# A change to a kernel

A Trainium2 kernel in raw Bass. Each change is traced through the code before it is run; then its result is given, and at the end why.

## The inputs

The reference program's inputs, by name, type and shape:

~~~text
x: float32 [3125, 128]
src: int32 [50000]
dst: int32 [50000]
edge_attr_4: float32 [50000, 4]
L0_gnn_enc_W: float32 [4, 128]
L0_gnn_enc_b: float32 [128]
L0_gnn_eW1: float32 [384, 256]
L0_gnn_eb1: float32 [256]
L0_gnn_eW2: float32 [256, 128]
L0_gnn_eb2: float32 [128]
L0_gnn_eg: float32 [128]
L0_gnn_ebeta: float32 [128]
L0_gnn_nW1: float32 [256, 256]
L0_gnn_nb1: float32 [256]
L0_gnn_nW2: float32 [256, 128]
L0_gnn_nb2: float32 [128]
L0_gnn_ng: float32 [128]
L0_gnn_nbeta: float32 [128]
~~~

## The kernel

This version passes the check below. Parts that the changes do not touch are left out, as marked.

~~~python
from contextlib import ExitStack
import concourse.bass as bass
from concourse import mybir
F32, F16, F8, I32 = mybir.dt.float32, mybir.dt.float16, mybir.dt.float8e4, mybir.dt.int32
ALU = mybir.AluOpType
ACT = mybir.ActivationFunctionType
AX = mybir.AxisListType
ds = bass.ds
P = 128
N, E = 3125, 50000
D, H, RAW, STEPS, EPS = 128, 256, 4, 4, 1e-5
TPG = 4
GE = TPG * P
G1 = -(-E // GE)
NT = -(-N // P)
NPAD = NT * P
# ... lines 17 to 19 left out
CH = 5
NCH = NT // CH
CW = CH * P
EP, EC = 125, 400
R = 4
R8 = 8
RE = 8
HOLD = 2
BIAS_ACT = True
R12 = 12
LAG = 4
EARLY = 4
SHIFTS = (16, 24, 32, 40, 48)
HALF_N = P // 2
# ... lines 34 to 44 stand in the diff
        def sb(name, shape, dt):
            return ctx.enter_context(nc.sbuf_tensor(name, shape, dt))
        def sem(name):
            return ctx.enter_context(nc.semaphore(name))
        def dram(name, shape, dt):
            return nc.dram_tensor(name, shape, dt, kind="Internal").ap()
        node_tables = dram("node_tables", [2, NPAD, 2 * H], F16)
        p_table, q_table = node_tables[0, :, :], node_tables[1, :, :]
        matrices = dram("matrices", [G2, P, GE // 2], F32)
        state = dram("state", [G2, P, TPG * 2 * D], F16)
# ... lines 55 to 62 stand in the diff
        idx_all = sb("idx_all", [P, G2, TPG], I32)
        rel_all = sb("rel_all", [P, TPG, P], F32)
# ... lines 65 to 69 left out
        part_cmp = sb("part_cmp", [P, 1], F32)
# ... lines 71 to 82 left out
        w_pq = sb("w_pq", [P, 2, H], F32)
# ... lines 84 to 87 left out
        p_bias = sb("p_bias", [P, H], F16)
# ... lines 89 to 91 left out
        beta_sum = sb("beta_sum", [P, 1], F32)
        ones16 = sb("ones16", [P, P], F16)
        ident16 = sb("ident16", [P, P], F16)
        ident32 = sb("ident32", [P, P], F32)
        node_iota = sb("node_iota", [P, P], F16)
# ... lines 97 to 102 stand in the diff
            a = cut[0]
            cut[0] += words
            assert cut[0] <= ARENA, cut[0]
            v = arena[:, a:a + words]
            return v if dt == F32 else v.bitcast(dt)
# ... lines 108 to 112 left out
        gu = [take(GE) for _ in range(R)]
        e_new = [take(GE) for _ in range(R)]
        rows_at = cut[0]
# ... lines 116 to 126 stand in the diff
        xf = [take(CW).rearrange("p (t f) -> p t f", t=CH) for _ in range(2)]
        stn = [take(8) for _ in range(2)]
# ... lines 129 to 136 left out
        cut[0] = 0
        pq = [take(2 * H, F16).rearrange("p (k s e) -> p k s e", s=2, k=2) for _ in range(CH)]
        cut[0] = rows_at
# ... lines 140 to 142 left out
        cut[0] = q_at
        un = take(CW).rearrange("p (t f) -> p t f", t=CH)
        cut[0] = 0
# ... lines 146 to 155 left out
        cut[0] = SCRATCH
# ... lines 157 to 159 left out
        s_int = take(GE, I32)
        rel16 = take(GE // 2, F16)
# ... lines 162 to 168 stand in the diff
        def gtake(words, dt=F32):
            a = gcut[0]
# ... lines 171 to 195 left out
        psum = ctx.enter_context(nc.psum_tensor("psum", [P, 8, 512], F32))
        def ps_h(k):
            return psum[:, 2 * k:2 * k + 2, :]
        def ps_v(k):
            return psum[:, 4 + k, :]
# ... lines 201 to 206 stand in the diff
            def __init__(self, prefix):
# ... lines 208 to 212 left out
        SU = Sems("setup")
        GS = Sems("general")
        Z = Sems("init")
        ES = Sems("edge")
        ND = Sems("node")
        fenced = sem("fenced")
        phase = sem("phase")
# ... lines 220 to 222 left out
        def fence(eng):
            eng.sem_inc(fenced, 1)
# ... lines 225 to 239 left out
        def setup_sp(sp):
            def load(dst, src, name="w"):
                sp.dma_start(dst, src).then_inc(SU(name), 16)
# ... lines 243 to 255 left out
            load(ng_row[:, :], ng.partition_broadcast(P), "w")
            load(nbeta_row[:, :], nbeta.partition_broadcast(P), "w")
# ... lines 258 to 263 stand in the diff
            sp.wait_ge(SU("zeroed"), 1)
# ... lines 265 to 271 stand in the diff
            load(x0_all[0:N - whole * P, whole, :], x_in[whole * P:N, :], "x")
            sp.wait_ge(SU("flag"), 1)
# ... lines 274 to 284 stand in the diff
            sp.wait_ge(SU("cols"), 4)
# ... lines 286 to 292 stand in the diff
            sp.dma_start(g_attr[0:EP, :, :], attr_in.rearrange("(p e) w -> p e w", p=EP).bitcast(I32)).then_inc(GS("in"), 16)
# ... lines 294 to 299 left out
            sp.sem_inc(GS("ready"), 1)
            sp.wait_ge(GS("sorted"), 1)
            sp.dma_start(g_all, records.rearrange("(g e) w -> g e w", e=GE)).then_inc(GS("back"), 16)
            sp.wait_ge(GS("attr"), 1)
            sp.dma_start(attr_p.rearrange("(g e) w -> g e w", e=GE).bitcast(I32), g_attr2).then_inc(GS("attr_out"), 16)
            sp.wait_ge(GS("attr_out"), 16)
        def setup_pool(pool):
# ... lines 307 to 309 left out
            pool.memset(ones16[:, :], 1.0).then_inc(SU("const"), 1)
            pool.memset(ident32[:, :], 0.0).then_inc(SU("ident"), 1)
# ... lines 312 to 324 left out
        def general_pool(pool):
# ... lines 326 to 331 left out
            def column_pair(j):
                for k in range(2):
                    if later(j):
                        pool.wait_ge(GS(f"put{k}"), 16 * j)
                    pool.tensor_copy(g_stage[k], g_rec[:, ds(2 * j + k, 1), :].rearrange("p a w -> p (a w)")).then_inc(GS("staged"), 1)
                    pool.tensor_copy(g_spos[k], g_pos[:, ds(2 * j + k, 1)]).then_inc(GS("staged"), 1)
# ... lines 338 to 346 left out
            pool.sem_inc(GS("sorted"), 1)
        def setup_dve(dve):
            chain = SU("dve")
            n = [0]
            def done(i):
                i.then_inc(chain, 1)
# ... lines 353 to 363 stand in the diff
            done(dve.memset(wide_col[:, :], 0.0))
# ... lines 365 to 386 left out
            dve.sem_inc(SU("width"), 1)
# ... lines 388 to 423 left out
            dve.tensor_copy(rel_all[:, :, 0:G2], psum[:, 2, :].rearrange("p (t g) -> p t g", t=TPG)[:, :, 0:G2]).then_inc(SU("cols"), 1)
# ... lines 425 to 428 left out
            dve.tensor_copy(win[0:1, 0:G2], psum[0:1, 0, 128:128 + G2]).then_inc(SU("cols"), 1)
            dve.tensor_scalar(half_win[0:1, :, 0:G2], psum[0:1, 0, 2 * P:4 * P].rearrange("a (h g) -> a h g", h=2)[:, :, 0:G2], 2.0, None, ALU.mult).then_inc(SU("cols"), 1)
# ... lines 431 to 437 left out
            enc = enc_bd[:, :, :].rearrange("a t f -> a (t f)")
# ... lines 439 to 474 left out
            def done(i):
                i.then_inc(c, 1)
                n[0] += 1
                dve.wait_ge(c, n[0])
# ... lines 479 to 512 left out
            dve.tensor_copy(g_attr2, g_all[:, :, 2:2 + RAW]).then_inc(GS("attr"), 1)
# ... lines 514 to 543 left out
        class Groups:
            U = R
            def __init__(self, S, lo, hi):
                self.S, self.lo, self.hi = S, lo, hi
            def loop(self, eng, body, back, ahead):
                U = self.U
# ... lines 550 to 571 left out
            def ring(self, g):
                return 16 * (g // R + 1)
# ... lines 574 to 585 left out
                def store_matrices(g):
                    if g not in here:
                        return
                    sp.wait_ge(S("oht"), count(g))
                    sp.wait_ge(S("oh"), count(g))
                    sp.dma_start(matrices[g, :, :], both0[g % R]).then_inc(S(f"oh{g % R}"), 16)
# ... lines 592 to 619 left out
                def turn(g):
                    if g not in here:
                        return
                    pe.wait_ge(S(f"at{g % R}"), ring(g))
                    if g - 2 in here:
                        pe.wait_ge(S("atlo"), count(g - 2))
                    pe.transpose(psum[0:TPG * RAW + 1, g % 2, 0:P], at_in[g % R], ident32[:, :]).then_inc(S("atT"), 1)
                def encode(g):
                    if g not in here:
                        return
                    pe.wait_ge(S("atlo"), count(g))
                    if g - 2 in here:
                        pe.wait_ge(S("enc"), count(g - 2))
                    pe.matmul(psum[:, 2 + g % 2, :], at16[g % 2][0:96, :], enc16[:, :],
                              start=True, stop=True).then_inc(S("encm"), 1)
# ... lines 635 to 672 left out
                def turned(g):
                    if g not in here:
                        return
                    act.wait_ge(S("atT"), count(g))
                    if g - 2 in here:
                        act.wait_ge(S("encm"), count(g - 2))
                    for row in (0, 32):
                        x = act.copy(at16[g % 2][row:row + TPG * RAW + 1, :], psum[0:TPG * RAW + 1, g % 2, 0:P])
                    x.then_inc(S("atc"), 1)
                def silu(g):
                    if g not in here:
                        return
                    act.wait_ge(S("encm"), count(g))
                    if g - R in here:
                        act.wait_ge(S("lo"), count(g - R))
                    act.activation(e0[g % R], psum[:, 2 + g % 2, :], ACT.Silu).then_inc(S("enc"), 1)
                def high(g):
                    if g not in here:
                        return
                    k = g % R
                    act.wait_ge(S("enc"), count(g))
                    if g - R in here:
                        act.wait_ge(S(f"st{k}"), ring(g - R))
                    act.copy(st0[k][:, 0, :], e0[k]).then_inc(S("hi"), 1)
# ... lines 697 to 718 left out
            def pool(self, pool):
                S, here, count = self.S, self.here, self.count
                for g in here:
                    k = g % R
                    pool.wait_ge(S("hi"), count(g))
                    pool.tensor_tensor(st0[k][:, 1, :], e0[k], st0[k][:, 0, :], ALU.subtract).then_inc(S("lo"), 1)
# ... lines 725 to 737 left out
                    dve.tensor_scalar(oht0[k], rel_b[k], part_cmp[:, :], None, ALU.is_equal, saturate=False).then_inc(S("oht"), 1)
# ... lines 739 to 773 left out
        I1, I2 = Init(Z, 0, G1, True), Init(Z, G1, G2, False)
        class Edge(Groups):
# ... lines 776 to 781 left out
            def ring(self, s, i, off, r=R):
                return s * len(range(off % r, self.per_step, r)) + i * (self.U // r) + off // r + 1
# ... lines 784 to 849 left out
            def pe_parts(self, pe, s):
                S, U = self.S, self.U
# ... lines 852 to 932 left out
            def act_parts(self, act, s):
                S, U = self.S, self.U
                c = lambda i, off: s * self.per_step + U * i + off + 1
                def silu(i, off):
                    if not self.has(i, off):
                        return
                    k2 = off % 2
                    act.wait_ge(S("h"), c(i, off))
                    if self.has(i, off - 2):
                        act.wait_ge(S("v"), c(i, off - 2))
                    act.activation(hh[k2], ps_h(k2), ACT.Silu).then_inc(S("hh"), 1)
                    act.activation(ps_h(k2), ps_h(k2), ACT.Silu).then_inc(S("h32"), 1)
# ... lines 945 to 958 left out
                def turned(i, off):
                    if not self.has(i, off):
                        return
                    k2 = off % 2
                    act.wait_ge(S("transposed"), c(i, off))
                    if self.has(i, off - 2):
                        act.wait_ge(S("h"), c(i, off - 2))
                    act.copy(eT[k2], ps_t[:, :].rearrange("c (k e) -> c k e", k=2)).then_inc(S("eT"), 1)
# ... lines 967 to 989 left out
            def dve_slots(self, dve, s):
                S, U = self.S, self.U
                c = lambda i, off: s * self.per_step + U * i + off + 1
                def low(i, off):
                    if not self.has(i, off):
                        return
                    k2 = off % 2
                    dve.wait_ge(S("hh"), c(i, off))
                    dve.wait_ge(S("h32"), c(i, off))
                    if self.has(i, off - 2):
                        dve.wait_ge(S("v"), c(i, off - 2))
                    dve.scalar_tensor_tensor(hl[k2], ps_h(k2), 1.0, hh[k2], ALU.mult, ALU.subtract).then_inc(S("hl"), 1)
# ... lines 1002 to 1056 left out
                    dve.tensor_tensor(agg[:, ds(w, P)], agg[:, ds(w, P)], ps_a[:, 0:P], ALU.add).then_inc(S("added"), 1)
# ... lines 1058 to 1083 left out
            def dve(self, dve, s):
                slot = self.dve_slots(dve, s)
                def body(i):
                    for j in range(self.U):
                        slot(i, j)
                self.loop(dve, body, back=LAG + 3, ahead=0)
        class Fast:
            def __init__(self, S):
                self.S = S
            def ring(self, n, r=R):
                return n // r + 1
            def gathered(self, n):
# ... lines 1096 to 1118 stand in the diff
                                     q_table.rearrange("n (s e) -> (n s) e", s=2)[ds(w, P), :]).then_inc(S(f"q{k}"), 16)
                def store(n):
                    sp.wait_ge(S("el"), n + 1)
# ... lines 1122 to 1135 stand in the diff
                        load_matrices(n)
                node(sp, s)
            def pool(self, pool, s):
                S = self.S
# ... lines 1140 to 1145 stand in the diff
                    for t in range(TPG):
                        if t == HOLD and n > R:
# ... lines 1148 to 1152 left out
            def pe(self, pe, s, node):
                S = self.S
                first, last = s * G1, (s + 1) * G1 - 1
# ... lines 1156 to 1162 stand in the diff
                    fence(pe)
                    for half in range(2):
# ... lines 1165 to 1170 left out
                    for t in range(TPG):
                        for half in range(2):
                            for p in range(2):
                                x = pe.matmul(ps_h(k2)[:, half, t * P:(t + 1) * P],
# ... lines 1175 to 1181 stand in the diff
                            x = pe.matmul(ps_h(k2)[:, half, :], w[:, cols], turned_in[n % RE][:, p, :],
                                          start=False, stop=w is w1_lo, skip_group_check=True)
                    x.then_inc(S("h"), 1)
                def output(n):
                    k2 = n % 2
                    if BIAS_ACT and n - first >= 2:
                        pe.wait_ge(S("seed"), n - 2 * s - 1)
                    else:
                        if n >= 2:
                            pe.wait_ge(S("gu"), n - 1)
                        pe.matmul(ps_v(k2), ones16[:, :], v_bias[:, :], start=True, stop=False, skip_group_check=True)
                    pe.wait_ge(S("hl"), n + 1)
                    for t in range(TPG):
                        for half in range(2):
# ... lines 1196 to 1199 left out
                def turn_back(n):
# ... lines 1201 to 1208 left out
                    x.then_inc(S("turned"), 1)
                def node_sums(n):
                    if n < first:
                        return
# ... lines 1213 to 1231 stand in the diff
                turn_back(last - 3)
                node_sums(last - 6)
# ... lines 1234 to 1239 left out
                pe.wait_ge(S("gu"), last + 1)
# ... lines 1241 to 1250 left out
                pe.wait_ge(S("added"), last + 1)
# ... lines 1252 to 1259 left out
            def act(self, act, s, node):
                S = self.S
                first, last = s * G1, (s + 1) * G1 - 1
                def silu(n):
                    k2 = n % 2
                    act.wait_ge(S("h"), n + 1)
                    if n >= 2:
                        act.wait_ge(S("v"), n - 1)
                    act.activation(hh[k2], ps_h(k2), ACT.Silu).then_inc(S("hh"), 1)
                    act.activation(ps_h(k2), ps_h(k2), ACT.Silu).then_inc(S("h32"), 1)
                def seed(n):
                    if not BIAS_ACT or n - first < 2:
                        return
                    act.wait_ge(S("gu"), n - 1)
                    act.copy(ps_v(n % 2).rearrange("p (t f) -> p t f", t=TPG),
                             v_row[:, :].unsqueeze(1).to_broadcast([P, TPG, D])).then_inc(S("seed"), 1)
                def squares(n):
                    k2, pair = n % 2, n // 2 % 2
# ... lines 1278 to 1287 left out
                def high(n):
# ... lines 1289 to 1292 left out
                    if n >= R:
                        act.wait_ge(S("sum"), n - R + 1)
                        if n - R < (STEPS - 1) * G1:
# ... lines 1296 to 1307 stand in the diff
                high(last - 3)
                node_hidden(1)
# ... lines 1310 to 1327 left out
            def dve(self, dve, s, node):
                S = self.S
                first, last = s * G1, (s + 1) * G1 - 1
                def here(n):
                    return first <= n <= last
                def low(n):
# ... lines 1334 to 1360 left out
                def scale(n, t):
# ... lines 1362 to 1364 left out
                    if t == 0:
                        dve.wait_ge(S("newton"), self.newton_base(n) + NEWTON_OPS)
                        dve.wait_ge(S("gu"), n + 1)
                        dve.wait_ge(S("turned"), n + 1)
# ... lines 1369 to 1374 left out
                def low_new(n):
# ... lines 1376 to 1379 left out
                    dve.scalar_tensor_tensor(st_out[k][:, 1, :], e_new[k], 1.0, st_out[k][:, 0, :],
                                             ALU.mult, ALU.subtract).then_inc(S("el"), 1)
# ... lines 1382 to 1384 left out
                def add_window(n, w):
                    if not here(n):
                        return
# ... lines 1388 to 1396 stand in the diff
                        add_window(n - LAG - 3, w)
# ... lines 1398 to 1405 left out
                    else:
# ... lines 1407 to 1410 left out
                        for t in range(TPG):
                            scale(n - LAG, t)
                        gains(n - 1)
# ... lines 1414 to 1419 stand in the diff
                        shift(SHIFTS.index(g))
                    if g - 4 in SHIFTS and node.final:
                        add_root(SHIFTS.index(g - 4))
                update(0, nothing)
                for g in range(G1 + 4, G1 + 6):
                    slot(first + g)
# ... lines 1426 to 1431 stand in the diff
                    last_norm(1)
                    update(3, nothing)
# ... lines 1434 to 1448 left out
        S1, S2 = Edge(ES, 0, G1, G2), Edge(ES, G1, G2, G2)
        F1 = Fast(ES)
        HALF = CW // 2
# ... lines 1452 to 1458 left out
        class Node:
# ... lines 1460 to 1470 left out
            def pe(self, pe, s):
                self.schedule(*self.pe_parts(pe, s))
            def act(self, act, s):
                hidden, output, tables, normalise = self.act_parts(act, s)
                self.schedule(hidden, output, lambda c: (tables(c), normalise(c)))
# ... lines 1476 to 1499 left out
            def pe_parts(self, pe, s):
                S = self.S
                def hidden(c):
# ... lines 1503 to 1505 left out
                    for j, (half, m) in enumerate(QUARTERS):
                        if 4 * c + j >= 2:
                            pe.wait_ge(S("act1"), 4 * a + j - 1)
                        cols = slice(c * CW + half * HALF, c * CW + (half + 1) * HALF)
# ... lines 1510 to 1512 left out
                def output(c, after):
# ... lines 1514 to 1518 left out
                    for t in range(CH):
                        pe.wait_ge(S("act1"), 4 * a + (2 if t < 2 else 4))
                        pe.matmul(ps_u(t), ones16[:, :], u_bias[:, :], start=True, stop=False, skip_group_check=True)
                        for k in range(2):
                            x = pe.matmul(ps_u(t), hN[c % 2][:, k, t * P:(t + 1) * P], nw2[:, k, :], start=False, stop=k == 1,
                                          skip_group_check=True)
# ... lines 1525 to 1552 left out
            def act_parts(self, act, s):
# ... lines 1554 to 1577 left out
                def tables(c):
# ... lines 1579 to 1581 left out
                    for part, tiles in enumerate((CH - 1, 1)):
                        act.wait_ge(S("xTp"), 2 * b + part + 1)
                        first = c * CW + part * (CH - 1) * P
# ... lines 1585 to 1601 left out
            def dve_parts(self, dve, s):
# ... lines 1603 to 1630 left out
                def last_norm(c):
# ... lines 1632 to 1634 left out
                    def done(n, x):
                        x.then_inc(S("final"), 1)
                        dve.wait_ge(S("final"), steps + n)
# ... lines 1638 to 1649 left out
                    dve.scalar_tensor_tensor(nmf[c % 2], bag[:, :, 0:1].rearrange("p t s -> p (t s)"), -1.0, nvf[c % 2],
                                             ALU.mult, ALU.mult).then_inc(S("centre"), 1)
                def low(c, t):
                    if not self.tables or c < 0:
                        return
                    _, b = self.counts(s, c)
                    dve.wait_ge(S("phi"), CH * b + t + 1)
                    dve.tensor_tensor(pq[t][:, :, 1, :], ps_p(t).rearrange("p (k h) -> p k h", k=2),
                                      pq[t][:, :, 0, :], ALU.subtract).then_inc(S("plo"), 1)
                return update, low, last_norm, shift, add_root
            def dve(self, dve, s):
                update, low, last_norm, shift, add_root = self.dve_parts(dve, s)
# ... lines 1662 to 1670 left out
        node_mid = Node(ND, True, True, False)
        node_end = Node(ND, True, False, True)
        def general_or_not(eng, then, otherwise=lambda: None):
            with eng.If(eng.value_load(flag[0:1, 0:1], min_val=0, max_val=1) > 0):
                then()
# ... lines 1676 to 1682 stand in the diff
            dve.wait_ge(k, s * 5 + 2)
            n = [s * 5 + 2]
            def done(i):
                i.then_inc(k, 1)
# ... lines 1687 to 1695 stand in the diff
                begin(eng, s)
                edges(eng, s)
                end_phase()
                eng.wait_ge(phase, 3 + 3 * s + 1)
# ... lines 1700 to 1702 left out
                eng.wait_ge(phase, 3 + 3 * s + 2)
# ... lines 1704 to 1709 stand in the diff
            if looped:
# ... lines 1711 to 1719 left out
        def _(sp):
# ... lines 1721 to 1774 stand in the diff
def kernel(**inputs):
# ... lines 1776 to 1780 left out
    arrays, args = {}, []
    for name in _INS:
        a = _np.ascontiguousarray(inputs[name])
# ... lines 1784 to 1789 stand in the diff
~~~

## The check

Each version is built for the chip and then run in the instruction-level simulator with its race detector on. The run must end, and the outputs must be finite and agree with the reference within bounds. A version can fail by a data race, a semaphore race, a deadlock, NaN or inf, wrong values, a read of memory that it has not written, or a refusal by the build. The simulator fills memory that was never written with NaN and refuses most reads of bytes that still belong to an earlier tile.

## Change 1, to the kernel above

~~~diff
--- before.py
+++ after.py
@@ -34,11 +34,11 @@
 HALF_E = GE // 2
 SORT = 15616
 SCRATCH = SORT + GE * 12
-ARENA = SCRATCH + 4400
+ARENA = SCRATCH + 5440
 RSQRT_SEED = float(0x5F3759DF)
 NEWTON = 3
 NEWTON_OPS = 2 + 3 * NEWTON
-def build_program(nc, x_in, src_in, dst_in, attr_in, enc_W, enc_b, eW1, eb1, eW2, eb2, eg, ebeta,
+def build_program(nc, attr_t, x_in, src_in, dst_in, attr_in, enc_W, enc_b, eW1, eb1, eW2, eb2, eg, ebeta,
                   nW1, nb1, nW2, nb2, ng, nbeta, out):
     ctx = ExitStack()
     with ctx:
@@ -55,8 +55,8 @@
         rel_rows = dram("rel_rows", [G2, GE], F16)
         attr_p = dram("attr_p", [G2 * GE, RAW], F32)
         records = dram("records", [G2 * GE, 8], I32)
-        agg = sb("agg", [P, NPAD], F32)
-        degree = sb("degree", [P, NPAD], F32)
+        agg_deg = sb("agg_deg", [P, 2, NPAD], F32)
+        agg, degree = agg_deg[:, 0, :], agg_deg[:, 1, :]
         x0_all = sb("x0_all", [P, NT, D], F32)
         x_all = sb("x_all", [P, NT, D], F32)
         xT_all = sb("xT_all", [P, NPAD], F32)
@@ -97,6 +97,7 @@
         part_iota = sb("part_iota", [P, 1], F32)
         enc_bd = sb("enc_bd", [TPG * RAW + 1, TPG, D], F32)
         enc16 = sb("enc16", [3 * 32, TPG * D], F16)
+        enc5 = sb("enc5", [RAW + 1, D], F32)
         arena = sb("arena", [P, ARENA], F32)
         cut = [0]
         def take(words, dt=F32):
@@ -116,11 +117,16 @@
         rows = [take(TPG * H, F16).rearrange("p (t c) -> p t c", t=TPG) for _ in range(R)]
         q_at = cut[0]
         q_win = [take(H, F16) for _ in range(R)]
+        eT_at = cut[0]
         eT = [take(GE, F16).rearrange("p (k e) -> p k e", k=2) for _ in range(2)]
+        cut[0] = eT_at
         turned_in = st_in
         both = [take(GE // 2) for _ in range(R12)]
         oh = [x[:, 0:GE // 4].bitcast(F8) for x in both]
         oht = [x[:, GE // 4:GE // 2].bitcast(F8) for x in both]
+        at5 = [take(GE) for _ in range(R)]
+        rel_w = [take(GE // 2, F16) for _ in range(R)]
+        e0f = [take(GE) for _ in range(2)]
         nv = [take(2 * TPG) for _ in range(2)]
         rs = [take(2 * TPG) for _ in range(2)]
         nt = [take(2 * TPG) for _ in range(2)]
@@ -162,7 +168,6 @@
         tmpw = take(GE)
         tmpv = take(GE)
         red = take(16)
-        zero = take(GE)
         cut[0] = 0
         gp = arena[:, 0:SORT]
         gcut = [0]
@@ -201,6 +206,7 @@
         ps_t = psum[:, 6, :].bitcast(F16)
         ps_e = psum[:, 6, :]
         ps_a = psum[:, 7, :]
+        ps_x = psum[:, 7, 2 * P:4 * P]
         def nothing(*unused):
             pass
         class Sems:
@@ -258,6 +264,8 @@
             for k in range(2):
                 load(nb1_col[:, k:k + 1], nb1[k * P:(k + 1) * P].rearrange("(p a) -> p a", a=1), "w")
             load(beta_col[:, :], ebeta.rearrange("(p a) -> p a", a=1), "w")
+            load(enc5[0:RAW, :], enc_W, "w")
+            load(enc5[RAW:RAW + 1, :], enc_b.rearrange("(a f) -> a f", a=1), "w")
             load(p_bias32[:, :], eb1.rearrange("(a f) -> a f", a=1), "w")
             load(tmpv[0:1, 2 * D:3 * D], eb2.rearrange("(a f) -> a f", a=1), "w")
             load(tmpv[0:1, 3 * D:4 * D], nb2.rearrange("(a f) -> a f", a=1), "w")
@@ -265,7 +273,7 @@
             for t in range(TPG):
                 load(enc_bd[t * RAW:(t + 1) * RAW, t, :], enc_W, "w")
                 load(enc_bd[TPG * RAW:TPG * RAW + 1, t, :], enc_b.rearrange("(a f) -> a f", a=1), "w")
-            sp.wait_ge(SU("xzero"), 2)
+            sp.wait_ge(SU("xzero"), 1)
             whole = N // P
             for t in range(0, whole, 4):
                 load(x0_all[:, t:t + 4, :], x_in[t * P:(t + 4) * P, :].rearrange("(t p) f -> p t f", p=P), "x")
@@ -274,11 +282,7 @@
             with sp.If(sp.value_load(flag[0:1, 0:1], min_val=0, max_val=1) > 0):
                 general_sp(sp)
             with sp.Else():
-                sp.dma_start(attr_p[0:E, :].rearrange("e w -> (e w)").rearrange("(a b) -> a b", a=100),
-                             attr_in.rearrange("e w -> (e w)").rearrange("(a b) -> a b", a=100)).then_inc(SU("attr"), 16)
-                sp.dma_start(attr_p[E:G1 * GE, :].rearrange("e w -> (e w)").rearrange("(a b) -> a b", a=16),
-                             zero[0:16, 0:(G1 * GE - E) * RAW // 16]).then_inc(SU("attr"), 16)
-                sp.wait_ge(SU("attr"), 32)
+                sp.nop()
             sp.wait_ge(SU("rel"), 1)
             sp.dma_start(rel_rows[:, :], rel16[0:G2, :]).then_inc(SU("relrow"), 16)
             sp.wait_ge(SU("relrow"), 16)
@@ -286,7 +290,7 @@
             sp.wait_ge(SU("weights"), 1)
             sp.wait_ge(SU("xcopy"), 1)
             sp.sem_inc(phase, 1)
-        NW = 16 * (16 + 2 * TPG)
+        NW = 16 * (18 + 2 * TPG)
         def general_sp(sp):
             sp.dma_start(g_dst[0:EP, :], dst_in.rearrange("(p e) -> p e", p=EP)).then_inc(GS("in"), 16)
             sp.dma_start(g_src[0:EP, :], src_in.rearrange("(p e) -> p e", p=EP)).then_inc(GS("in"), 16)
@@ -353,11 +357,10 @@
                 n[0] += 1
                 dve.wait_ge(chain, n[0])
             done(dve.memset(red, 0.0))
-            dve.memset(zero, 0.0).then_inc(SU("xzero"), 1)
             done(dve.memset(p_bias[:, :], 0.0))
             done(dve.memset(v_bias[:, :], 0.0))
             done(dve.memset(u_bias[:, :], 0.0))
-            done(dve.memset(degree[:, :], 0.0))
+            done(dve.memset(agg_deg[:, :, :], 0.0))
             dve.memset(x0_all[:, N // P, :], 0.0).then_inc(SU("xzero"), 1)
             done(dve.memset(rel_all[:, :, :], 0.0))
             done(dve.memset(beta_sum[:, :], 0.0))
@@ -1096,23 +1099,156 @@
                 return self.S(f"rows{n % R}"), 16 * TPG * self.ring(n)
             def newton_base(self, n):
                 return n // 2 * NEWTON_OPS
+            def before(self, k, r):
+                return len(range(k, G1, r))
+            def input_loads(self, sp):
+                def load(n):
+                    k = n % R
+                    if n >= R:
+                        sp.wait_ge(Z("oht"), n - R + 1)
+                        sp.wait_ge(Z("encm"), 2 * (n - R) + 2)
+                    count = min(GE, E - n * GE)
+                    sp.dma_start(at5[k][0:RAW, 0:count], attr_t[:, n * GE:n * GE + count]).then_inc(Z(f"at{k}"), 16)
+                    sp.dma_start(rel_w[k], rel_rows[n:n + 1, :].rearrange("a e -> (a e)").partition_broadcast(P)).then_inc(Z(f"rb{k}"), 16)
+                return load
+            def begin_sp(self, sp):
+                load = self.input_loads(sp)
+                sp.wait_ge(Z("one"), R)
+                for n in range(R):
+                    load(n)
+                for t in range(NT):
+                    sp.wait_ge(Z("tab_lo"), t + 1)
+                    sp.dma_start(node_tables[:, t * P:(t + 1) * P, :].rearrange("k n e -> n k e"),
+                                 pq[t % R].rearrange("p k s e -> p k (s e)")).then_inc(Z(f"tab{t % R}"), 16)
+                for k in range(R):
+                    sp.wait_ge(Z(f"tab{k}"), 16 * len(range(k, NT, R)))
+            def encode_halves(self, pe):
+                def encode(n, h):
+                    if n >= G1:
+                        return
+                    if h == 0:
+                        pe.wait_ge(Z(f"at{n % R}"), 16 * self.ring(n))
+                    if n or h:
+                        pe.wait_ge(Z("enc"), 2 * n + h)
+                    pe.matmul(ps_x, enc5[:, :], at5[n % R][0:RAW + 1, h * HALF_E:(h + 1) * HALF_E],
+                              start=True, stop=True, skip_group_check=True).then_inc(Z("encm"), 1)
+                return encode
+            def begin_pe(self, pe):
+                quads = -(-NT // TPG)
+                def turn(q):
+                    if q >= quads:
+                        return
+                    if q >= 3:
+                        pe.wait_ge(Z("tab_xT"), q - 2)
+                    for t in range(q * TPG, min((q + 1) * TPG, NT)):
+                        x = pe.transpose(psum[:, 4 + q % 3, (t % TPG) * P:(t % TPG + 1) * P], x_all[:, t, :], ident32[:, :])
+                    x.then_inc(Z("tab_turn"), 1)
+                def project(t):
+                    pe.wait_ge(Z("tab_xT"), t // TPG + 1)
+                    if t >= R:
+                        pe.wait_ge(Z("tab_lo"), t - R + 1)
+                    pe.matmul(psum[:, t % R, :], xT_all[:, t * P:(t + 1) * P], w_pq[:, :, :].rearrange("p k h -> p (k h)"),
+                              start=True, stop=False, skip_group_check=True)
+                    pe.matmul(psum[:, t % R, 0:H], ones16[:, :], p_bias[:, :], start=False, stop=True,
+                              skip_group_check=True).then_inc(Z("tab_pq"), 1)
+                encode = self.encode_halves(pe)
+                turn(0)
+                turn(1)
+                for t in range(NT):
+                    project(t)
+                    if t % TPG == 0:
+                        turn(t // TPG + 2)
+                    if t in (2, 8, 12, 16):
+                        j = (2, 8, 12, 16).index(t)
+                        encode(j // 2, j % 2)
+            def encode_acts(self, act):
+                def silu(n, h):
+                    if n >= G1:
+                        return
+                    act.wait_ge(Z("encm"), 2 * n + h + 1)
+                    if n >= 2 and h == 0:
+                        act.wait_ge(Z("lo"), n - 1)
+                    act.activation(e0f[n % 2][:, h * HALF_E:(h + 1) * HALF_E], ps_x, ACT.Silu).then_inc(Z("enc"), 1)
+                def high(n):
+                    if n >= G1:
+                        return
+                    act.wait_ge(Z("enc"), 2 * n + 2)
+                    if n >= RE:
+                        act.wait_ge(self.S("turned"), n - RE + 1)
+                    act.copy(turned_in[n % RE][:, 0, :], e0f[n % 2]).then_inc(Z("hi"), 1)
+                return silu, high
+            def begin_act(self, act):
+                def turned(q):
+                    first, last = q * TPG, min((q + 1) * TPG, NT)
+                    if first >= NT:
+                        return
+                    act.wait_ge(Z("tab_turn"), q + 1)
+                    act.copy(xT_all[:, first * P:last * P], psum[:, 4 + q % 3, 0:(last - first) * P]).then_inc(Z("tab_xT"), 1)
+                silu, high = self.encode_acts(act)
+                turned(0)
+                turned(1)
+                for t in range(NT):
+                    act.wait_ge(Z("tab_pq"), t + 1)
+                    if t >= R:
+                        act.wait_ge(Z(f"tab{t % R}"), 16 * (t // R))
+                    act.copy(pq[t % R][:, :, 0, :], psum[:, t % R, :].rearrange("p (k h) -> p k h", k=2)).then_inc(Z("tab_hi"), 1)
+                    if t % TPG == 0:
+                        turned(t // TPG + 2)
+                    if t in (4, 10, 14, 18):
+                        j = (4, 10, 14, 18).index(t)
+                        silu(j // 2, j % 2)
+                    if t in (20, 21):
+                        high(t - 20)
+            def first_matrices(self, dve):
+                def matrices_of(n):
+                    if n >= G1:
+                        return
+                    k = n % R
+                    if n >= R12:
+                        dve.wait_ge(self.S("sum"), n - R12 + 1)
+                        dve.wait_ge(self.S(f"oh{k}"), 16 * self.ring(n - R12))
+                    dve.wait_ge(Z(f"rb{k}"), 16 * self.ring(n))
+                    dve.tensor_scalar(oht[n % R12], rel_w[k], part_cmp[:, :], None, ALU.is_equal, saturate=False).then_inc(Z("oht"), 1)
+                    dve.tensor_tensor(oh[n % R12].rearrange("p (t n) -> p t n", t=TPG),
+                                      node_iota[:, :].unsqueeze(1).to_broadcast([P, TPG, P]),
+                                      rel_all[:, :, n:n + 1].to_broadcast([P, TPG, P]), ALU.is_equal, saturate=False).then_inc(Z("oh"), 1)
+                def low(n):
+                    if n >= G1:
+                        return
+                    dve.wait_ge(Z("hi"), n + 1)
+                    dve.scalar_tensor_tensor(turned_in[n % RE][:, 1, :], e0f[n % 2], 1.0, turned_in[n % RE][:, 0, :],
+                                             ALU.mult, ALU.subtract).then_inc(Z("lo"), 1)
+                return matrices_of, low
+            def begin_dve(self, dve):
+                matrices_of, low = self.first_matrices(dve)
+                for k in range(R):
+                    dve.memset(at5[k][0:RAW + 1, :], 1.0).then_inc(Z("one"), 1)
+                matrices_of(0)
+                matrices_of(1)
+                for t in range(NT):
+                    dve.wait_ge(Z("tab_hi"), t + 1)
+                    dve.tensor_tensor(pq[t % R][:, :, 1, :], psum[:, t % R, :].rearrange("p (k h) -> p k h", k=2),
+                                      pq[t % R][:, :, 0, :], ALU.subtract).then_inc(Z("tab_lo"), 1)
+                low(0)
             def sp(self, sp, s, node):
                 S = self.S
+                load_inputs = self.input_loads(sp)
+                def store_matrices(n):
+                    sp.wait_ge(Z("oh"), n + 1)
+                    sp.dma_start(matrices[n, :, :], both[n % R12]).then_inc(S(f"oh{n % R}"), 16)
                 def load_state(n):
-                    if n >= RE:
-                        sp.wait_ge(S("turned"), n - RE + 1)
-                    if n >= G1:
-                        sp.wait_ge(S(f"out{(n - G1) % R}"), 16 * self.ring(n - G1))
+                    sp.wait_ge(S("turned"), n - RE + 1)
+                    sp.wait_ge(S(f"out{(n - G1) % R}"), 16 * self.ring(n - G1))
                     sp.dma_start(turned_in[n % RE].rearrange("f k (t e) -> f (k t) e", t=TPG),
                                  state[n % G1, :, :], transpose=True).then_inc(S(f"st{n % RE}"), 16)
                 def load_matrices(n):
-                    if n >= R:
-                        sp.wait_ge(S("h"), n - R + 1)
-                    if n >= R12:
-                        sp.wait_ge(S("sum"), n - R12 + 1)
+                    sp.wait_ge(S("h"), n - R + 1)
+                    sp.wait_ge(S("sum"), n - R12 + 1)
                     sp.dma_start(both[n % R12], matrices[n % G1, :, :]).then_inc(S(f"oh{n % R}"), 16)
                 def load_rows(n):
                     k = n % R
+                    if s == 0 and n >= R:
+                        sp.wait_ge(S("h"), n - R + 1)
                     for h in range(2):
                         w = sp.value_load(half_win[0:1, h, n % G1:n % G1 + 1], min_val=0, max_val=2 * (N - HALF_N))
                         sp.dma_start(q_win[k][:, h * H:(h + 1) * H],
@@ -1122,14 +1258,21 @@
                     sp.dma_start(state[n % G1, :, :], st_out[n % R].rearrange("p k e -> p (k e)")).then_inc(S(f"out{n % R}"), 16)
                 first = s * G1
                 for n in range(first, first + G1 + LAG + 6):
-                    if n < first + G1:
-                        if s == 0 or n >= first + 3:
+                    if first + 3 <= n < first + G1:
+                        if s:
                             load_state(n)
                             load_matrices(n)
+                        elif n + 1 < G1:
+                            load_inputs(n + 1)
+                    if s == 0 and 3 <= n < G1 + 3:
+                        store_matrices(n - 3)
                     if first <= n - LAG - 6 < first + G1 and s < STEPS - 1:
                         store(n - LAG - 6)
                     if n < first + G1:
                         load_rows(n)
+                if s == 0:
+                    for k in range(R):
+                        sp.wait_ge(S(f"oh{k}"), 16 * self.before(k, R))
                 if s < STEPS - 1:
                     for n in range(first + G1, first + G1 + 3):
                         load_state(n)
@@ -1140,6 +1283,9 @@
                 if s:
                     for t in range(CH):
                         pool.wait_ge(ND(f"tab{t}"), 16 * NCH * s)
+                else:
+                    for k in range(R):
+                        pool.wait_ge(Z(f"tab{k}"), 16 * len(range(k, NT, R)))
                 for n in range(s * G1, (s + 1) * G1):
                     if n >= R:
                         pool.wait_ge(S("src"), n - R + 1)
@@ -1156,7 +1302,10 @@
                 def hidden(n):
                     k, k2 = n % R, n % 2
                     both_hot = oht[n % R12]
-                    pe.wait_ge(S(f"oh{k}"), 16 * self.ring(n))
+                    if s:
+                        pe.wait_ge(S(f"oh{k}"), 16 * self.ring(n))
+                    else:
+                        pe.wait_ge(Z("oht"), n + 1)
                     pe.wait_ge(S(f"q{k}"), 32 * self.ring(n))
                     if n >= 2:
                         pe.wait_ge(S("hl"), n - 1)
@@ -1175,7 +1324,10 @@
                                               rows[k][:, t, p * H + half * D:p * H + half * D + D], ident16[:, :],
                                               start=False, stop=False, skip_group_check=True)
                     x.then_inc(S("src"), 1)
-                    pe.wait_ge(S(f"st{n % RE}"), 16 * self.ring(n, RE))
+                    if s:
+                        pe.wait_ge(S(f"st{n % RE}"), 16 * (self.ring(n, RE) - self.before(n % RE, RE)))
+                    else:
+                        pe.wait_ge(Z("lo"), n + 1)
                     for half in range(2):
                         cols = slice(half * D, (half + 1) * D)
                         for w, p in ((w1_hi, 0), (w1_hi, 1), (w1_lo, 0)):
@@ -1213,19 +1365,33 @@
                     pe.wait_ge(S("el"), n + 1)
                     if n:
                         pe.wait_ge(S("added"), n)
+                    if s == 0:
+                        pe.wait_ge(Z("oh"), n + 1)
                     fence(pe)
+                    for t in range(TPG if s == 0 else 0):
+                        pe.matmul(ps_a[:, P:2 * P], ones16[:, :], oh[n % R12][:, t * P:(t + 1) * P],
+                                  start=t == 0, stop=t == TPG - 1, skip_group_check=True)
                     for t in range(TPG):
                         for p in range(2):
                             x = pe.matmul(ps_a[:, 0:P], st_out[n % R][:, p, t * P:(t + 1) * P], oh[n % R12][:, t * P:(t + 1) * P],
                                           start=t == 0 and p == 0, stop=t == TPG - 1 and p == 1, skip_group_check=True)
                     x.then_inc(S("sum"), 1)
-                node_hidden, node_output, node_tables_of = node.pe_parts(pe, s)
+                chunk_hidden, node_output, node_tables_of = node.pe_parts(pe, s)
+                def node_hidden(c):
+                    if s == 0:
+                        pe.wait_ge(SU("seeded"), c + 1)
+                    chunk_hidden(c)
+                encode = self.encode_halves(pe) if s == 0 else nothing
                 if s:
                     pe.wait_ge(ND("plo"), NT * s)
+                else:
+                    pe.wait_ge(Z("tab_lo"), NT)
                 for n in range(first, last + 1):
                     hidden(n)
+                    encode(n + 2, 0)
                     if n > first:
                         output(n - 1)
+                    encode(n + 2, 1)
                     turn_back(n - LAG)
                     node_sums(n - LAG - 3)
                 output(last)
@@ -1296,12 +1462,16 @@
                             act.wait_ge(S(f"out{k}"), 16 * self.ring(n - R))
                     act.copy(st_out[k][:, 0, :], e_new[k]).then_inc(S("eh"), 1)
                 node_hidden, node_output, node_tables_of, normalise = node.act_parts(act, s)
+                encode_silu, encode_high = self.encode_acts(act) if s == 0 else (nothing, nothing)
                 for n in range(first, last + 1):
                     silu(n)
                     seed(n)
+                    encode_silu(n + 2, 0)
                     if n > first:
                         squares(n - 1)
                     high(n - LAG - 1)
+                    encode_silu(n + 2, 1)
+                    encode_high(n + 2)
                 squares(last)
                 high(last - 4)
                 node_hidden(0)
@@ -1388,9 +1558,23 @@
                     if n:
                         dve.wait_ge(S("added"), n)
                     dve.wait_ge(S("sum"), n + 1)
-                    dve.tensor_tensor(agg[:, ds(w, P)], agg[:, ds(w, P)], ps_a[:, 0:P], ALU.add).then_inc(S("added"), 1)
+                    if s == 0:
+                        dve.tensor_tensor(agg_deg[:, :, ds(w, P)], agg_deg[:, :, ds(w, P)],
+                                          ps_a[:, 0:2 * P].rearrange("p (k f) -> p k f", k=2), ALU.add).then_inc(S("added"), 1)
+                    else:
+                        dve.tensor_tensor(agg[:, ds(w, P)], agg[:, ds(w, P)], ps_a[:, 0:P], ALU.add).then_inc(S("added"), 1)
+                def seed_chunk(c):
+                    if s:
+                        return
+                    dve.wait_ge(S("added"), last + 1 if c == NCH - 1 else last - LAG - 3)
+                    cols = slice(c * CW, (c + 1) * CW)
+                    dve.scalar_tensor_tensor(agg[:, cols], degree[:, cols], beta_sum[:, :], agg[:, cols],
+                                             ALU.mult, ALU.add).then_inc(SU("seeded"), 1)
+                matrices_of, first_low = self.first_matrices(dve) if s == 0 else (nothing, nothing)
                 def slot(n):
                     w = window(n - LAG - 3)
+                    matrices_of(n + 2)
+                    first_low(n + 1)
                     low(n)
                     if n % 2:
                         root(n - 3, 0, 1)
@@ -1414,6 +1598,8 @@
                 update, low_table, last_norm, shift, add_root = node.dve_parts(dve, s)
                 for g in range(G1 + 4):
                     slot(first + g)
+                    if G1 - 1 <= g < G1 + 3:
+                        seed_chunk(g - G1 + 1)
                     if g in SHIFTS:
                         if s:
                             dve.wait_ge(node.S("xTp"), 2 * node.counts(s - 1, SHIFTS.index(g))[1] + 2)
@@ -1426,6 +1612,7 @@
                 update(1, nothing)
                 for g in range(G1 + 6, G1 + 7):
                     slot(first + g)
+                seed_chunk(NCH - 1)
                 if node.final:
                     last_norm(0)
                     update(2, nothing)
@@ -1676,7 +1863,7 @@
             with eng.Else():
                 eng.nop()
                 otherwise()
-        def step_bias(dve, s):
+        def step_bias(dve, s, seed=True, seeds=1):
             k = SU("bias")
             dve.tensor_tensor(beta_sum[:, :], beta_sum[:, :], beta_col[:, :], ALU.add).then_inc(k, 1)
             dve.tensor_tensor(p_bias32[:, :], p_bias32[:, :], beta_w1[:, :], ALU.add).then_inc(k, 1)
@@ -1687,9 +1874,10 @@
                 n[0] = n[0] + 1
                 dve.wait_ge(k, n[0])
             pair_p_bias(done, dve)
-            dve.tensor_scalar(agg[:, :], degree[:, :], beta_sum[:, :], None, ALU.mult).then_inc(SU("seeded"), 1)
-            dve.wait_ge(SU("seeded"), s + 1)
-        def general_steps(eng, init_extra, begin, edges, edges_extra, node, last_node, end_phase, looped):
+            if seed:
+                dve.tensor_scalar(agg[:, :], degree[:, :], beta_sum[:, :], None, ALU.mult).then_inc(SU("seeded"), 1)
+                dve.wait_ge(SU("seeded"), s + seeds)
+        def general_steps(eng, first_init, init_extra, begin, edges, edges_extra, node, last_node, end_phase, looped):
             def step(s, node):
                 eng.wait_ge(phase, 3 + 3 * s)
                 fence(eng)
@@ -1704,6 +1892,8 @@
                 fence(eng)
                 node(eng, s)
                 end_phase()
+            first_init(eng)
+            end_phase()
             eng.wait_ge(phase, 2)
             init_extra(eng)
             end_phase()
@@ -1721,54 +1911,48 @@
             def end_phase():
                 sp.sem_inc(phase, 1)
             def fast():
+                F1.begin_sp(sp)
                 for s in range(STEPS):
                     F1.sp(sp, s, node_of(s).sp)
             setup_sp(sp)
             sp.wait_ge(phase, 1)
-            I1.sp(sp)
-            sp.sem_inc(phase, 1)
-            general_or_not(sp, lambda: general_steps(sp, I2.sp, nothing, S1.sp, S2.sp, node_mid.sp, node_end.sp, end_phase, False), fast)
+            general_or_not(sp, lambda: general_steps(sp, I1.sp, I2.sp, nothing, S1.sp, S2.sp, node_mid.sp, node_end.sp, end_phase, False), fast)
         @block.gpsimd
         def _(pool):
             def fast():
-                pool.wait_ge(phase, 2)
                 for s in range(STEPS):
                     F1.pool(pool, s)
             setup_pool(pool)
             pool.wait_ge(phase, 1)
-            I1.pool(pool)
-            general_or_not(pool, lambda: general_steps(pool, I2.pool, nothing, S1.pool, S2.pool, nothing, nothing, nothing, False), fast)
+            general_or_not(pool, lambda: general_steps(pool, I1.pool, I2.pool, nothing, S1.pool, S2.pool, nothing, nothing, nothing, False), fast)
         @block.vector
         def _(dve):
             def fast():
-                dve.wait_ge(phase, 2)
+                F1.begin_dve(dve)
                 for s in range(STEPS):
-                    step_bias(dve, s)
+                    step_bias(dve, s, seed=s > 0, seeds=NCH)
                     F1.dve(dve, s, node_of(s))
             setup_dve(dve)
             dve.wait_ge(phase, 1)
-            I1.dve(dve)
-            general_or_not(dve, lambda: general_steps(dve, I2.dve, step_bias, S1.dve, S2.dve, node_mid.dve, node_end.dve, nothing, True), fast)
+            general_or_not(dve, lambda: general_steps(dve, I1.dve, I2.dve, step_bias, S1.dve, S2.dve, node_mid.dve, node_end.dve, nothing, True), fast)
         @block.scalar
         def _(act):
             def fast():
-                act.wait_ge(phase, 2)
+                F1.begin_act(act)
                 for s in range(STEPS):
                     F1.act(act, s, node_of(s))
             setup_act(act)
             act.wait_ge(phase, 1)
-            I1.act(act)
-            general_or_not(act, lambda: general_steps(act, I2.act, nothing, S1.act, S2.act, node_mid.act, node_end.act, nothing, True), fast)
+            general_or_not(act, lambda: general_steps(act, I1.act, I2.act, nothing, S1.act, S2.act, node_mid.act, node_end.act, nothing, True), fast)
         @block.tensor
         def _(pe):
             def fast():
-                pe.wait_ge(phase, 2)
+                F1.begin_pe(pe)
                 for s in range(STEPS):
                     F1.pe(pe, s, node_of(s))
             setup_pe(pe)
             pe.wait_ge(phase, 1)
-            I1.pe(pe)
-            general_or_not(pe, lambda: general_steps(pe, I2.pe, nothing, S1.pe, S2.pe, node_mid.pe, node_end.pe, nothing, True), fast)
+            general_or_not(pe, lambda: general_steps(pe, I1.pe, I2.pe, nothing, S1.pe, S2.pe, node_mid.pe, node_end.pe, nothing, True), fast)
 _INS = ['x', 'src', 'dst', 'edge_attr_4', 'L0_gnn_enc_W', 'L0_gnn_enc_b', 'L0_gnn_eW1', 'L0_gnn_eb1',
         'L0_gnn_eW2', 'L0_gnn_eb2', 'L0_gnn_eg', 'L0_gnn_ebeta', 'L0_gnn_nW1', 'L0_gnn_nb1', 'L0_gnn_nW2',
         'L0_gnn_nb2', 'L0_gnn_ng', 'L0_gnn_nbeta']
@@ -1784,6 +1968,9 @@
         arrays[f"in_{name}"] = a
         args.append(nc.dram_tensor(f"in_{name}", a.shape, _mybir.dt.from_np(a.dtype), kind="ExternalInput").ap())
     args.append(nc.dram_tensor("out_0", (N, D), _mybir.dt.float32, kind="ExternalOutput").ap())
+    attr_t = _np.ascontiguousarray(_np.asarray(inputs["edge_attr_4"]).T)
+    arrays["in_edge_attr_t"] = attr_t
+    args.insert(0, nc.dram_tensor("in_edge_attr_t", attr_t.shape, _mybir.dt.from_np(attr_t.dtype), kind="ExternalInput").ap())
     build_program(nc, *args)
     r = _run(nc, [arrays], core_ids=[0])
     return r.results[0]["out_0"]
~~~

### Trace

**Step 1. The diff, hunk by hunk.**
- ARENA grows by 1040 words, and `attr_t` becomes an input.
- `agg` and `degree` become views of `agg_deg`; `enc5` is added.
- `both` now starts at `eT_at`; `at5`, `rel_w` and `e0f` are new; `zero` goes. `ps_x` is bank 7, columns 256 to 511.
- Setup: two more "w" loads, NW 16 to 18, `xzero` 2 to 1, and the `attr_p` copy is dropped.
- Fast gains `begin_*`, `input_loads`, `encode_*`, `first_matrices` and `store_matrices`, with semaphores Z("one","at","rb","oht","oh","encm","enc","hi","lo","tab…") and S(oh0..3).
- Step 0 sums degrees into `ps_a[:, P:2P]`, and `seed_chunk` uses SU("seeded").
- Init I1 moves into the general branch.

**Step 2. Setup counts.** The removed memset of `zero` carried one `xzero` increment, and the wait drops to 1, which `dve.memset(x0_all[:, N // P, :], 0.0).then_inc(SU("xzero"), 1)` supplies. NW gains two and two `enc5` loads are added. The removed SU("attr") wait goes with its two DMAs. `attr_p` is read only through the general branch as printed. These counts agree.

**Step 3. Is `at5` complete before encode reads it?** `dve.memset(at5[k][0:RAW + 1, :], 1.0)` writes rows 0 to 4, and `sp.wait_ge(Z("one"), R)` orders the loads of rows 0 to 3 after it. Row 4 stays 1.0, the bias row. For n=97, count = 50000-49664 = 336, and the tail holds n=93's finite data. The reload at n waits `encm` at 2(n-4)+2, so both halves of n-4 have been read. Contraction is 5 rows on both operands, both fp32, with 256 output columns. Closed.

**Step 4. Do the table loops of `begin` deadlock?** For t=0..3, projection fills banks 0 to 3; t=4 waits `tab_lo` 1. Turns use banks 4 to 6, with turn(3) waiting `tab_xT` 1. ACT writes pq slot t%4 after `tab` reaches 16·(t//4). Encode(0,1) at t=8 waits enc 1, given by ACT at t=4; encode(1,1) at t=16 waits enc 3, given at t=14. ACT's `high` at 20 and 21 waits enc 2 and 4, both issued earlier. The last t=24 has all its partners. No cycle appears.

**Step 5. Steady state at s=0.** PE hidden(n) waits Z lo n+1, from `first_low(n)` in slot n-1, which needs hi n+1 from ACT trip n-2. ACT there needs encode(n,1) of PE trip n-2. With n=50: PE trip 48, ACT trip 48, DVE slot 49, PE trip 50. SP trip 50 loads input 51 after oht 48 and encm 96, both old. Trip 97 encodes nothing, since n+2 ≥ G1. It advances.

**Step 6. Seeding.** `seed_chunk(0..3)` runs after slots 97 to 100 and waits added ≥ 90; chunk 4 waits 98. Chunk 3 covers columns 1920 to 2559; whether groups 90 to 97 stay above that depends on the windows, which the general flag presumably guards in unprinted lines. Later steps wait s+5: 6 at s=1, after five chunk increments plus one. PE waits c+1. `step_bias(0)` changes `p_bias` only after DVE has passed `tab_lo` for all 25 tiles, so every projection is over. Closed as far as printed.

**Step 7. Semaphores of the stores: can a wait be met by another store?** SP issues
`sp.wait_ge(Z("oh"), n + 1)`, then `sp.dma_start(matrices[n, :, :], both[n % R12]).then_inc(S(f"oh{n % R}"), 16)`. There are 12 slots but four semaphores. The reader is
`dve.wait_ge(self.S(f"oh{k}"), 16 * self.ring(n - R12))`.

Take k=0. Stores 0, 4 and 8 go out at SP trips 3, 7 and 11, all on oh0. At slot 10, `matrices_of(12)` waits oh0 ≥ 16 before it rewrites both[0]. Which line makes store 4 wait for store 0's completion? Store 4 waits only Z oh 5, from `matrices_of(4)`; that call skips its wait, because 4 < R12. Store 8 likewise. Other SP waits between trips 3 and 7 are on oht, encm and h, none of which follows from store 0 landing. So no SP wait orders store 4's increments on oh0 after store 0's.

In the middle, store 40 waits only for `matrices_of(40)`, which awaited a count meant for store 28; store 36 may be in flight beside it on oh0. The final `16 * self.before(k, R)` waits for the full total and is sound.

The Trainium skill's DMA page says two DMAs in flight that share a semaphore let a wait for the earlier pass before it has landed, asks for one semaphore per in-flight slot, and says completion is not FIFO per issuing engine. Issue order on SP therefore does not by itself make store 4 follow store 0.

**Step 8. Are the other shared semaphores guarded?** `load_rows` gains `sp.wait_ge(S("h"), n - R + 1)`, and PE awaited q{k} before h, so one load per q semaphore is in flight. `at` is held by encm, `rb` by oht, `tab` by ACT's wait. Later `load_matrices` is held by h. The stores alone lack such a link.

**Step 9. Bank 7.** `encode(n + 2, 0)` writes `ps_x` after hidden(n), with waits on `at` and `enc`. DVE's add of group n-8 in slot n-1 reads `ps_a[:, 0:2 * P]` in the same bank after `sum`. At n=8: node_sums(0) ends PE trip 7, DVE adds group 0 in slot 7, and encode(10,0) follows in trip 8. Does anything PE awaits follow that add? hidden(8) waits hl 7, and Z lo 9 comes early in slot 7, ahead of the add. `added` is awaited only in node_sums. So a PE write and a DVE read of one bank may coincide, as may ACT's silu read and node_sums. The PSUM page of the Trainium skill calls that a collision by bank and quadrant, even for disjoint columns. The bytes are disjoint, so it counts only if banks themselves are compared and timings overlap.

Accumulation survives: each group's matmuls on PE are contiguous, and encode's `start=True` falls between groups.

**Step 10. Space and legality.** `agg_deg` replaces equal bytes. The arena adds 4160 bytes per partition and `enc5` 512; the total cannot be formed because several tiles are left out. The net take above `eT_at` is 4096-1024 = 3072 words, against an assert whose other terms are not printed. The 3-D DVE add has one PSUM input and one SBUF input, which is allowed.

**Step 11. Weighing.** Two candidates stand. On oh0..3 no increment of store n+4 is ordered after store n or after the wait meant for it. The bank 7 overlap depends on timing. The forecast is a semaphore race, at store 4 or at the wait of `matrices_of(12)`; a bank conflict is the second candidate.

Verdict before the run: it fails with a semaphore race (chance of passing: 24 in 100).

### Result

The version failed with a data race.

~~~text
PsumBankConflict: PSUM bank conflict (core 0): Activation READ(psum) and the earlier PE WRITE(psum) both use PSUM bank 7, partitions 0-31, and nothing orders them: the earlier instruction is PE instruction #530 and engine Activation is only synchronized with PE instructions through #510.
Prior Instruction I-94395 :  PE Matmult out=[dt.float32@psum_set+3584:[[4096, 128], [1, 128]]] in=[dt.float8e4@arena_set+74112:[[108800, 128], [1, 128]], dt.float16@arena_set+15232:[[54400, 128], [1, 128]]] start_tensor_calc=False stop_tensor_calc=True tile_size=(128, 128) tile_position=(0, 0)  update:S[edge_sum]++1
Current Instruction I-76571 : ACT Activation wait:S[init_encm]>=20 out=[dt.float32@arena_set+25344:[[27200, 128], [1, 256]]] in=[dt.float32@psum_set+3840:[[4096, 128], [1, 256]], 0, 1, 0] func=ActivationFunctionType.Silu  update:S[init_enc]++1
~~~

## Trying a fix

Step 9 found it. Activation's `ps_x` read at `init_encm` 20 is `silu(9, 1)`; PE #530, raising `edge_sum`, is `node_sums(0)` in bank 7. Nothing orders them. The repair must order both directions around every encode. Step 7's shared `oh` stores are ordered too, as a precaution.

~~~diff
--- before.py
+++ after.py
@@ -1131,4 +1131,6 @@
                     if n or h:
                         pe.wait_ge(Z("enc"), 2 * n + h)
+                    if h == 0 and n > LAG + 5:
+                        pe.wait_ge(self.S("added"), n - LAG - 5)
                     pe.matmul(ps_x, enc5[:, :], at5[n % R][0:RAW + 1, h * HALF_E:(h + 1) * HALF_E],
                               start=True, stop=True, skip_group_check=True).then_inc(Z("encm"), 1)
@@ -1236,4 +1238,6 @@
                 def store_matrices(n):
                     sp.wait_ge(Z("oh"), n + 1)
+                    if n >= R:
+                        sp.wait_ge(S(f"oh{n % R}"), 16 * (n // R))
                     sp.dma_start(matrices[n, :, :], both[n % R12]).then_inc(S(f"oh{n % R}"), 16)
                 def load_state(n):
@@ -1368,4 +1372,5 @@
                     if s == 0:
                         pe.wait_ge(Z("oh"), n + 1)
+                        pe.wait_ge(Z("enc"), min(2 * (n + LAG + 6), 2 * G1))
                     fence(pe)
                     for t in range(TPG if s == 0 else 0):
~~~

Encode 10 waits for `added` 1, and `node_sums(0)` for `enc` 20, so PE, Activation and DVE take bank 7 in turn. Each store follows its predecessor on the same semaphore. The new `added` wait in trip n needs DVE slot n-1, which by the printed order needs PE trip n-1 at most, so a deadlock is unlikely. The main risks are unprinted waits and faults in seeding or the node phase that the early stop hid. Chance of passing: 63 in 100.

The patched version passed the check.

The run confirms that all three hunks together pass; the patched version was not run on a chip, and the store wait was never tested alone. The patch cures the bank 7 fault, giving up overlap there and between stores on one `oh` semaphore. "both directions around every encode" is too wide: `if h == 0 and n > LAG + 5` rightly spares encodes 0 to 9, which follow no group sum. The deadlock forecast partly guessed at left-out slot lines.

## Why change 1 failed

The deciding rule, in the message and on the PSUM page of the Trainium skill, goes by bank and quadrant, not bytes. The page has disjoint columns collide too, so a chip would be harmed wherever the two overlap in time: colliding reads mostly return wrong data, near the edge of the overlap sometimes without an error. Before the change the edge encodings went to banks 2 and 3 in Init, and the fast path began behind `act.wait_ge(phase, 2)`. Bank 7 then had only PE's sums and DVE's adds in the printed steady loop, held in turn by `sum` and `added`.

The trace in hindsight. Step 9 named the pair, "as may ACT's silu read and node_sums", but left it a clause and said it counts "only if banks themselves are compared", although the page it cited had settled that. Setting `node_sums(0)` against the encode issued in the same trip, `encode(9, 1)`, shows no printed `enc` wait between them. Step 9's condition that "timings overlap" and step 11's "depends on timing" are therefore wrong for the check, which asks only whether the two accesses are ordered; on a chip a collision does need them to overlap.

Step 9's own pair, `encode(10, 0)` against DVE's add of group 0, also looks unordered in the printed lines; the new `added` wait orders it, though no run reported it. Its remark that `added` is awaited only in node_sums overlooks `pe.wait_ge(S("added"), last + 1)` after PE's loop, which comes too late to order trip 8.

Step 11 ranked step 7's shared `oh` semaphores first. No run reported them, so neither run shows whether the check would refuse them. The missing order is real on the printed lines: store 4's increment is ordered neither after the wait meant for store 0 nor after store 0's own increments. The patched version makes store 4 wait for store 0.

To carry over. When a change places a new matmul output in spare columns of a PSUM bank that another accumulation uses, list every engine's access to that bank and demand that semaphores order each cross-engine pair that shares a 32-partition quadrant, directly or through other engines, whatever the columns. Run by hand the first trip in which both users are active.
